# A change to a kernel

A Trainium2 kernel in raw Bass. Each change is traced through the code before it is run; then its result is given, and at the end why.

## The inputs

From the reference program:

~~~python
kernel_name = 'mk_conv_seq_d1_conv_nhwc192_r4_ff4c45'
~~~

The reference program's inputs, by name, type and shape:

~~~text
x: float32 [16, 56, 56, 48]
L0_conv_norm1_g: float32 [48]
L0_conv_norm1_b: float32 [48]
L0_conv_qkv_w: float32 [48, 144]
L0_conv_qkv_b: float32 [144]
L0_conv_rpb_table: float32 [169, 6]
L0_conv_proj_w: float32 [48, 48]
L0_conv_proj_b: float32 [48]
L0_conv_norm2_g: float32 [48]
L0_conv_norm2_b: float32 [48]
L0_conv_fc1_w: float32 [48, 192]
L0_conv_fc1_b: float32 [192]
L0_conv_fc2_w: float32 [192, 48]
L0_conv_fc2_b: float32 [48]
~~~

## The kernel

This version passes the check below.

~~~python
import numpy as np
import concourse.bass as bass
from concourse import mybir
from contextlib import ExitStack
B, H, W, C = 16, 56, 56, 48
WS, SS, NH = 7, 3, 6
N = WS * WS
HD = C // NH
HID = 4 * C
NWX = W // WS
EPS = 1e-5
UW = 16
UNITS = B * (H // WS) * NWX // UW
EDGE = UNITS - UNITS // (H // WS)
TOK = UW * N
CH = 7
PT = TOK // CH
HALF = TOK // 2
PAIRS = UW // 2
G, HP = 2, 3
GP = 64
AP_ = GP + N
FULL = 128
KQ = 32
KD = HP * HD
MROW = KQ + KD
HL = 2 * C + 1
COLS = HP * N
CP = HD + 1
SX, SWT = 4096.0, 64.0
SQ = 16.0
SB = SQ * SQ
SM = 4096.0
SV = 64.0
SO = 256.0
LOGP = 8 * float(np.log(2.0))
WQ = 0
WK = FULL
WV = 2 * FULL
WF1 = WV + C
WF1B = WF1 + FULL
WP = WF1B + 2 * FULL
WCOLS = WP + C
HTOK = 4 * PT
TLAG = 3
PLAG = 5
GW = HTOK + FULL - PT
def exists(u):
    return not isinstance(u, int) or 0 <= u < UNITS
def done(u):
    return min(max(u + 1, 0), UNITS) if isinstance(u, int) else u + 1
def wait(engine, semaphore, value):
    if not (isinstance(value, int) and value <= 0):
        engine.wait_ge(semaphore, value)
def t_pair(t, slot):
    return (t - 1, slot - TLAG) if slot >= TLAG else (t - 2, slot - TLAG + PAIRS)
def v_pair(t, slot):
    return (t - 1, slot - PLAG) if slot >= PLAG else (t - 2, slot - PLAG + PAIRS)
def lin_at(t, k):
    if not isinstance(t, int):
        return 6 * t + 1 + k
    return (4 * done(t) + (min(k, 4) if exists(t + 1) else 0) + done(t - 4) + (1 if k > 4 and exists(t - 3) else 0)
            + done(t - 1) + (1 if k > 5 and exists(t) else 0))
def swin_block_kernel(nc, x, weights, gains, shifts, w2, b2, rpb, headrow_d, grow_d, maskt, ident, onescol, out):
    f32, f16 = mybir.dt.float32, mybir.dt.float16
    ALU, ACT, AX = mybir.AluOpType, mybir.ActivationFunctionType, mybir.AxisListType
    ctx = ExitStack()
    with ctx:
        def sb(name, shape, dt, within=ctx):
            return within.enter_context(nc.sbuf_tensor(name, shape, dt))
        def sem(name):
            return ctx.enter_context(nc.semaphore(name))
        xres = sb("xres", [PT, UNITS, CH * C], f32)
        nmean = sb("nmean", [PT, CH], f32)
        xc = sb("xc", [PT, CH, C], f32)
        sq = sb("sq", [PT, CH, C], f32)
        ssum = sb("ssum", [PT, CH], f32)
        var = sb("var", [PT, CH], f32)
        rstd = sb("rstd", [PT, CH], f32)
        mhalf = sb("mhalf", [PT, CH], f32)
        xn = sb("xn", [PT, CH, C], f32)
        xtok = sb("xtok", [PT, CH, FULL], f16)
        wh = sb("wh", [HL, WCOLS], f16)
        wl = sb("wl", [HL, WCOLS], f16)
        w2h = sb("w2h", [128, 3, C], f16)
        w2l = sb("w2l", [128, 3, C], f16)
        b2t = sb("b2t", [PT, C], f32)
        idt = sb("idt", [FULL, FULL], f16)
        banks = [ctx.enter_context(nc.psum_tensor(f"bank{i}", [128, 512], f32)) for i in range(7)]
        psT = ctx.enter_context(nc.psum_tensor("psT", [128, 1024], f16))
        lin, sc, st, po = banks[0], banks[1:3], banks[3:5], banks[5:7]
        s_x = [sem(f"x_loaded{i}") for i in range(2)]
        s_const = sem("constants_loaded")
        s_prep = sem("weights_prepared")
        s_prep_p = sem("shift_products")
        s_link = sem("preparation_chain")
        s_sum = sem("sums_ready")
        s_mean = sem("mean_ready")
        s_xc = sem("centred")
        s_sq = sem("squared")
        s_var = sem("variance_ready")
        s_pow = sem("rstd_ready")
        s_xn = sem("normalized")
        s_xhi = sem("x_high_ready")
        s_xlo = sem("x_low_ready")
        s_xtp = sem("x_transposed")
        s_xT = sem("xT_ready")
        s_lin = sem("lin_full")
        s_linfree = sem("lin_free")
        s_high = sem("qk_high_ready")
        s_vhigh = sem("v_high_ready")
        s_sb = sem("score_operands_ready")
        s_tb = sem("tscore_operands_ready")
        s_qbh = sem("q_low_blocks_ready")
        s_s = sem("scores_full")
        s_max = sem("rowmax_ready")
        s_m16 = sem("m16_ready")
        s_mtp = sem("m_transposed")
        s_mT = sem("mT_ready")
        s_mrow = sem("m_rows_written")
        s_st = sem("tscores_full")
        s_exp = sem("probs_ready")
        s_pl = sem("probs_low_ready")
        s_pv = sem("pv_done")
        s_rsum = sem("rsum_ready")
        s_norm = sem("attention_normalized")
        s_ohi = sem("o_high_ready")
        s_olo = sem("o_low_ready")
        s_otp = sem("o_transposed")
        s_OT = sem("OT_ready")
        s_pads = sem("mlp_pads_ready")
        s_h = sem("hidden_full")
        s_g = sem("gelu_ready")
        s_gl = sem("gelu_low_ready")
        s_x1b = sem("x1_with_bias")
        s_y = sem("y_full")
        s_yo = sem("y_ready")
        s_store = [sem(f"stored{i}") for i in range(2)]
        NCONST = 16 * 14
        def x_of(u):
            return xres[:, bass.ds(u, 1), :].rearrange("p u (c n) -> p (u c) n", n=C)
        def ln_sum(dve, u):
            nc.vector.tensor_reduce(ssum[:, :], x_of(u), AX.X, ALU.add).then_inc(s_sum, 1)
        def ln_mean(dve, n):
            dve.wait_ge(s_sum, 2 * n - 1)
            nc.vector.tensor_scalar(nmean[:, :], ssum[:, :], -1.0 / C, None, ALU.mult).then_inc(s_mean, 1)
        def ln_centre(pool, u, n):
            pool.wait_ge(s_mean, n)
            nc.gpsimd.tensor_tensor(xc[:, :, :], x_of(u), nmean[:, :].unsqueeze(2).to_broadcast([PT, CH, C]),
                                    ALU.add).then_inc(s_xc, 1)
        def ln_square(act, n):
            act.wait_ge(s_xc, n)
            nc.scalar.activation(sq[:, :, :], xc[:, :, :], ACT.Square).then_inc(s_sq, 1)
        def ln_sum_squares(dve, n):
            dve.wait_ge(s_sq, n)
            nc.vector.tensor_reduce(ssum[:, :], sq[:, :, :], AX.X, ALU.add).then_inc(s_sum, 1)
        def ln_variance(dve, n):
            dve.wait_ge(s_sum, 2 * n)
            nc.vector.tensor_scalar(var[:, :], ssum[:, :], 1.0 / C, EPS, ALU.mult, ALU.add).then_inc(s_var, 1)
        def ln_rsqrt(pool, n):
            pool.wait_ge(s_var, n)
            nc.gpsimd.tensor_tensor(rstd[:, :], var[:, :], mhalf[:, :], ALU.pow).then_inc(s_pow, 1)
        def ln_scale(pool, n):
            pool.wait_ge(s_pow, n + 1)
            nc.gpsimd.tensor_tensor(xn[:, :, :], xc[:, :, :], rstd[:, :].unsqueeze(2).to_broadcast([PT, CH, C]),
                                    ALU.mult).then_inc(s_xn, 1)
        def ln_high(act, n):
            act.wait_ge(s_xn, n)
            wait(act, s_xtp, n - 1)
            nc.scalar.activation(xtok[:, :, 0:C], xn[:, :, :], ACT.Copy, scale=SX).then_inc(s_xhi, 1)
        def ln_low(dve, n):
            dve.wait_ge(s_xhi, n)
            nc.vector.scalar_tensor_tensor(xtok[:, :, C:2 * C], xn[:, :, :], SX, xtok[:, :, 0:C],
                                           ALU.mult, ALU.subtract).then_inc(s_xlo, 1)
        def x_transposes(pe, n):
            pe.wait_ge(s_xlo, n)
            for c in range(CH):
                i = nc.tensor.transpose(psT[:, c * PT:(c + 1) * PT], xtok[:, c, :], idt[0:PT, 0:PT])
            i.then_inc(s_xtp, 1)
        actx = ExitStack()
        ctx.enter_context(actx)
        def sba(name, shape, dt):
            return sb(name, shape, dt, actx)
        w32 = sba("w32", [HL, WCOLS], f32)
        gain = sba("gain", [2 * C, 2], f32)
        shift = sba("shift", [C, 2, HL], f32)
        w2f = sba("w2f", [128, 3, C], f32)
        rpb32 = sba("rpb32", [AP_, 2, COLS], f32)
        mask32 = sba("mask32", [AP_, 4, COLS], f32)
        bs_h = sba("bs_h", [AP_, 4, COLS], f16)
        bt_h = sba("bt_h", [AP_, 4, COLS], f16)
        bt_l = sba("bt_l", [AP_, 4, COLS], f16)
        headrow = sba("headrow", [FULL, HP], f32)
        grow = sba("grow", [FULL, G], f32)
        xT = [sba(f"xT{i}", [HL, UW, GP], f16) for i in range(2)]
        QA = [sba(f"QA{i}", [FULL, UW, N], f16) for i in range(2)]
        KA = [sba(f"KA{i}", [FULL, UW, N], f16) for i in range(2)]
        QB = [sba(f"QB{i}", [FULL, UW, N], f16) for i in range(2)]
        QAg = [sba(f"QAg{i}", [FULL, UW, G, GP], f16) for i in range(2)]
        KAh = [sba(f"KAh{i}", [FULL, HP, UW, N], f16) for i in range(2)]
        KAg = [sba(f"KAg{i}", [FULL, UW, G, GP], f16) for i in range(2)]
        QAh = [sba(f"QAh{i}", [FULL, HP, UW, N], f16) for i in range(2)]
        QBh = [sba(f"QBh{i}", [FULL, HP, UW, N], f16) for i in range(2)]
        Vh = [sba(f"Vh{i}", [AP_, 2, PAIRS, HP, G * CP], f16) for i in range(2)]
        Vl = [sba(f"Vl{i}", [AP_, 2, PAIRS, HP, G * CP], f16) for i in range(2)]
        rowmax = sba("rowmax", [AP_, UW, HP], f32)
        m16 = sba("m16", [AP_, FULL], f16)
        mT = sba("mT", [HP * UW, AP_], f16)
        p32 = [sba(f"p32_{i}", [AP_, 2, HP, N], f32) for i in range(4)]
        ph = [sba(f"ph{i}", [AP_, HP, 2, GP], f16) for i in range(4)]
        pl = [sba(f"pl{i}", [AP_, HP, 2, GP], f16) for i in range(4)]
        rsum = sba("rsum", [AP_, 2, 4 * HP * 2 * G], f32)
        on = sba("on", [AP_, PAIRS, C], f32)
        otok = sba("otok", [AP_, PAIRS, FULL], f16)
        OT = sba("OT", [HL, TOK + FULL - PT], f16)
        def v_src(w, g):
            return lin[w * GP:w * GP + N, 0:PAIRS * C].rearrange("p (a g d) -> p a g d", g=G, d=HD)[:, :, g, :]
        def v_dst(V, par, w, g):
            return V[par][g * GP:g * GP + N, w, :, :, g * CP:g * CP + HD].rearrange("p a h d -> p (a h) d")
        def attention_phase(e, step):
            for t in range(-2, TLAG):
                step(t, t % 2, False)
            with e.Fori(3, EDGE - 2, 2) as i:
                step(i, 1, False)
                step(i + 1, 0, False)
            for t in range(EDGE - 1, EDGE + 2):
                step(t, t % 2, False)
            with e.Fori(EDGE + 2, UNITS - 3, 2) as i:
                step(i, 0, True)
                step(i + 1, 1, True)
            for t in range(UNITS - 2, UNITS + 3):
                step(t, t % 2, True)
        def wrapped(u, late):
            return u >= EDGE if isinstance(u, int) else late
        block = actx.enter_context(nc.Block())
        @block.sync
        def _(sp):
            for dst, src in ((w32, weights), (gain, gains), (shift, shifts), (w2f, w2), (b2t, b2), (rpb32, rpb),
                             (mask32, maskt), (idt, ident), (headrow, headrow_d), (grow, grow_d), (Vh[0], onescol[0]),
                             (Vh[1], onescol[0]), (Vl[0], onescol[1]), (Vl[1], onescol[1])):
                sp.dma_start(dst[:], src).then_inc(s_const, 16)
            def load(u, par):
                wait(sp, s_x[par], 8 * (u - par))
                sp.dma_start(xres[:, bass.ds(u, 1), :], x[bass.ds(u, 1), :, :].rearrange("u p n -> p u n")).then_inc(s_x[par], 16)
            for u in range(3):
                load(u, u % 2)
            def step(t, par, late):
                if exists(t + 5) and not late:
                    load(t + 5, 1 - par)
                if isinstance(t, int) and t == EDGE + 1:
                    load(t + 6, par)
                if exists(t - 1):
                    sp.wait_ge(s_mT, done(t - 1))
                    sp.wait_ge(s_qbh, done(t - 1))
                    for g in range(G):
                        sp.dma_start(QBh[1 - par][MROW + g:MROW + g + 1, :, :, :].rearrange("o a w n -> o (a w) n"),
                                     mT[:, g * GP:g * GP + N]).then_inc(s_mrow, 16)
            attention_phase(sp, step)
        @block.gpsimd
        def _(pool):
            nc.gpsimd.memset(mhalf[:, :], -0.5).then_inc(s_pow, 1)
            pool.wait_ge(s_pow, 1)
            pool.wait_ge(s_prep, 1)
            def step(t, par, late):
                def low(u, p):
                    pool.wait_ge(s_exp, PAIRS * u + p + 1)
                    nc.gpsimd.tensor_tensor(pl[p % 4][:, :, :, 0:N].rearrange("p a w n -> p w a n"), p32[p % 4][:, :, :, :],
                                            ph[p % 4][:, :, :, 0:N].rearrange("p a w n -> p w a n"),
                                            ALU.subtract).then_inc(s_pl, 1)
                for s in range(PAIRS):
                    u, p = t_pair(t, s)
                    if exists(u):
                        low(u, p)
                    if exists(t + 2):
                        if s == 1:
                            ln_centre(pool, t + 2, t + 3)
                        if s == 3:
                            ln_rsqrt(pool, t + 3)
                        if s == 4:
                            ln_scale(pool, t + 3)
                    if exists(t) and s >= 5:
                        hp = s - 5
                        dst, src = QBh[par][:, hp, :, :], QB[par]
                        lo = 0
                        if hp == 0:
                            pool.wait_ge(s_linfree, lin_at(t, 0))
                            nc.gpsimd.tensor_tensor(dst[:, 0, :], src[:, 0, :], headrow[:, 0:1].to_broadcast([FULL, N]),
                                                    ALU.mult)
                            lo = 1
                        i = nc.gpsimd.tensor_scalar(dst[:, lo:UW, :].rearrange("p w n -> p (w n)"),
                                                    src[:, lo:UW, :].rearrange("p w n -> p (w n)"),
                                                    headrow[:, hp:hp + 1], 1.0, ALU.mult, ALU.mult)
                        if hp == HP - 1:
                            i.then_inc(s_qbh, 1)
            attention_phase(pool, step)
        @block.scalar
        def _(act):
            act.wait_ge(s_prep, 1)
            def step(t, par, late):
                def qk_high(j):
                    dst = (KA, QA)[j // 2][1 - par][:, 8 * (j % 2):8 * (j % 2) + 8, :].rearrange("p w n -> p (w n)")
                    act.wait_ge(s_lin, lin_at(t, j) + 1)
                    if j == 0:
                        wait(act, s_tb, 4 * done(t - 1))
                    nc.scalar.activation(dst, lin[:, 0:HALF], ACT.Copy, scale=SQ / (SX * SWT)).then_inc(s_high, 1)
                def v_high():
                    act.wait_ge(s_lin, lin_at(t, 5) + 1)
                    wait(act, s_pv, PAIRS * done(t - 2))
                    for w in range(2):
                        for g in range(G):
                            i = nc.scalar.activation(v_dst(Vh, par, w, g), v_src(w, g), ACT.Copy, scale=SV / (SX * SWT))
                    i.then_inc(s_vhigh, 1)
                def exp(u, p):
                    act.wait_ge(s_st, PAIRS * u + p + 1)
                    wait(act, s_pv, PAIRS * u + p - 3)
                    src = st[p % 2][0:AP_, 0:2 * COLS].rearrange("p (w a n) -> p w a n", w=2, n=N)
                    nc.scalar.activation(ph[p % 4][:, :, :, 0:N].rearrange("p a w n -> p w a n"), src, ACT.Exp,
                                         scale=1.0 / SB)
                    nc.scalar.activation(p32[p % 4][:, :, :, :], src, ACT.Exp, scale=1.0 / SB).then_inc(s_exp, 1)
                for s in range(PAIRS):
                    if exists(t + 1) and 1 <= s < 5:
                        qk_high(s - 1)
                    if exists(t) and s == 6:
                        v_high()
                    u, p = t_pair(t, s)
                    if exists(u):
                        exp(u, p)
                    if exists(t - 3) and s == 1:
                        act.wait_ge(s_otp, done(t - 3))
                        nc.scalar.activation(OT[:, 0:TOK].rearrange("p (w n) -> p w n", n=N),
                                             psT[0:HL, :].rearrange("p (w n) -> p w n", n=GP)[:, :, 0:N],
                                             ACT.Copy).then_inc(s_OT, 1)
                    if exists(t + 2) and s == 2:
                        ln_square(act, t + 3)
                    if exists(t) and s in (3, 4):
                        if s == 3:
                            wait(act, s_st, PAIRS * done(t - 2))
                        nc.scalar.activation(QAh[par][:, s - 2, :, :], QA[par][:, :, :], ACT.Copy,
                                             scale=headrow[:, s - 2:s - 1]).then_inc(s_tb, 1)
                    if exists(t + 2) and s == 6:
                        ln_high(act, t + 3)
                    if exists(t - 2) and s == 6:
                        act.wait_ge(s_norm, 2 * done(t - 2))
                        nc.scalar.activation(otok[:, :, 0:C], on[:, :, :], ACT.Copy).then_inc(s_ohi, 1)
                    if exists(t + 2) and s == 7:
                        act.wait_ge(s_xtp, done(t + 2))
                        nc.scalar.activation(xT[par][:, :, 0:N], psT[0:HL, 0:TOK].rearrange("p (w n) -> p w n", n=N),
                                             ACT.Copy).then_inc(s_xT, 1)
            attention_phase(act, step)
        @block.tensor
        def _(pe):
            pe.wait_ge(s_const, NCONST)
            nc.tensor.matmul(banks[0][0:HL, 0:WF1], shift[:, 0, :], w32[0:C, 0:WF1], start=True, stop=True).then_inc(s_prep_p, 1)
            nc.tensor.matmul(banks[1][0:HL, 0:WP - WF1], shift[:, 1, :], w32[0:C, WF1:WP], start=True, stop=True)\
              .then_inc(s_prep_p, 1)
            pe.wait_ge(s_prep, 1)
            def step(t, par, late):
                def lin_free(k):
                    wait(pe, s_linfree, lin_at(t, k))
                def qk_piece(j):
                    col = (WK, WQ)[j // 2]
                    if j == 0:
                        pe.wait_ge(s_xT, done(t + 1))
                    lin_free(j)
                    tok = xT[1 - par][:, 8 * (j % 2):8 * (j % 2) + 8, 0:N]
                    nc.tensor.matmul(lin[:, 0:HALF], wh[:, col:col + FULL], tok, start=True, stop=False)
                    nc.tensor.matmul(lin[:, 0:HALF], wl[:, col:col + FULL], tok, start=False, stop=True).then_inc(s_lin, 1)
                def v_piece():
                    lin_free(5)
                    for p in range(PAIRS):
                        tok = xT[par][:, 2 * p:2 * p + 2, :].rearrange("p w n -> p (w n)")
                        dst = lin[:, p * C:(p + 1) * C]
                        nc.tensor.matmul(dst, tok, wh[:, WV:WV + C], start=True, stop=False)
                        i = nc.tensor.matmul(dst, tok, wl[:, WV:WV + C], start=False, stop=True)
                    i.then_inc(s_lin, 1)
                def bias_pair(bank, table, in_last_strip, p, start):
                    kind = 2 * in_last_strip
                    if p % 4 == 3:
                        src = table[:, kind:kind + 2, :]
                    else:
                        src = table[:, kind:kind + 1, :].to_broadcast([AP_, 2, COLS])
                    nc.tensor.matmul(bank[:, 0:2 * COLS].rearrange("p (w n) -> p w n", w=2), idt[0:AP_, :], src,
                                     start=start, stop=False, skip_group_check=True)
                def scores(p):
                    bank = sc[p % 2]
                    if p == 0:
                        pe.wait_ge(s_sb, done(t))
                    wait(pe, s_max, PAIRS * t + p - 1)
                    bias_pair(bank, bs_h, wrapped(t, late), p, True)
                    for w in range(2):
                        i = nc.tensor.matmul(bank[:, w * COLS:(w + 1) * COLS],
                                             QAg[par][:, 2 * p + w, :, :].rearrange("p g n -> p (g n)"),
                                             KAh[par][:, :, 2 * p + w, :], start=False, stop=True, skip_group_check=True)
                    i.then_inc(s_s, 1)
                def t_scores(u, upar, p):
                    bank = st[p % 2]
                    if p == 0:
                        pe.wait_ge(s_tb, 4 * done(u))
                        pe.wait_ge(s_mrow, 16 * G * done(u))
                    wait(pe, s_exp, PAIRS * u + p - 1)
                    bias_pair(bank, bt_h, wrapped(u, late), p, True)
                    bias_pair(bank, bt_l, wrapped(u, late), p, False)
                    for w in range(2):
                        for q in (QAh, QBh):
                            i = nc.tensor.matmul(bank[:, w * COLS:(w + 1) * COLS],
                                                 KAg[upar][:, 2 * p + w, :, :].rearrange("p g n -> p (g n)"),
                                                 q[upar][:, :, 2 * p + w, :], start=False, stop=True, skip_group_check=True)
                    i.then_inc(s_st, 1)
                def pv(u, upar, p):
                    pe.wait_ge(s_pl, PAIRS * u + p + 1)
                    if p == 0:
                        pe.wait_ge(s_linfree, lin_at(t, 0))
                    if p % 4 == 0:
                        wait(pe, s_norm, 2 * (u - 1) + p // 4 + 1)
                    for hp in range(HP):
                        at = (p % 4 * HP + hp) * 2 * G * CP
                        dst = po[p // 4][:, at:at + 2 * G * CP].rearrange("p (w n) -> p w n", w=2)
                        for k, (pr, v) in enumerate(((ph, Vh), (ph, Vl), (pl, Vh))):
                            i = nc.tensor.matmul(dst, pr[p % 4][:, hp, :, :].rearrange("p w n -> p (w n)"),
                                                 v[upar][:, :, p, hp, :], start=(k == 0), stop=(k == 2))
                    i.then_inc(s_pv, 1)
                for s in range(PAIRS):
                    if exists(t):
                        scores(s)
                    u, p = t_pair(t, s)
                    if exists(u):
                        t_scores(u, 1 - par if s >= TLAG else par, p)
                    if exists(t - 1) and s == 0:
                        pe.wait_ge(s_m16, done(t - 1))
                        pe.wait_ge(s_xT, done(t + 1))
                        nc.tensor.transpose(psT[:, 0:AP_], m16[:, :], idt[0:AP_, 0:AP_]).then_inc(s_mtp, 1)
                    if exists(t - 3) and s == 1:
                        pe.wait_ge(s_olo, done(t - 3))
                        pe.wait_ge(s_mT, done(t - 1))
                        for k in range(PAIRS):
                            i = nc.tensor.transpose(psT[:, k * FULL:k * FULL + AP_], otok[:, k, :], idt[0:AP_, 0:AP_])
                        i.then_inc(s_otp, 1)
                    u, p = v_pair(t, s)
                    if exists(u):
                        pv(u, 1 - par if s >= PLAG else par, p)
                    if exists(t + 1) and s < 4:
                        qk_piece(s)
                    if exists(t - 3) and s == 4:
                        pe.wait_ge(s_OT, done(t - 3))
                        lin_free(4)
                        for c in range(CH):
                            tok = OT[:, c * PT:c * PT + FULL]
                            dst = lin[:, c * C:(c + 1) * C]
                            nc.tensor.matmul(dst, tok, wh[:, WP:WP + C], start=True, stop=False)
                            i = nc.tensor.matmul(dst, tok, wl[:, WP:WP + C], start=False, stop=True)
                        i.then_inc(s_lin, 1)
                    if exists(t) and s == 5:
                        v_piece()
                    if exists(t + 2) and s == 7:
                        wait(pe, s_mT, done(t - 1))
                        wait(pe, s_OT, done(t - 3))
                        x_transposes(pe, t + 3)
            attention_phase(pe, step)
        @block.vector
        def _(dve):
            chain = [0]
            def link(i):
                chain[0] += 1
                i.then_inc(s_link, 1)
                dve.wait_ge(s_link, chain[0])
            for k in (*QAg, *KAg):
                nc.vector.memset(k[:, :, :, :], 0.0)
            for k in xT:
                nc.vector.memset(k[:, :, :], 0.0)
            nc.vector.memset(xtok[:, :, 2 * C:HL], SX)
            nc.vector.memset(xtok[:, :, HL:FULL], 0.0)
            nc.vector.memset(otok[:, :, 2 * C:HL], SO)
            nc.vector.memset(otok[:, :, HL:FULL], 0.0)
            nc.vector.memset(on[:, :, :], 0.0)
            nc.vector.memset(OT[:, TOK:TOK + FULL - PT], 0.0)
            for k in (*ph, *pl):
                nc.vector.memset(k[:, :, :, N:GP], 1.0)
            nc.vector.memset(m16[:, :], 0.0)
            dve.wait_ge(s_const, NCONST)
            dve.wait_ge(s_prep_p, 2)
            row = w32[2 * C:HL, :]
            link(nc.vector.tensor_tensor(row[:, 0:WF1], row[:, 0:WF1], banks[0][2 * C:HL, 0:WF1], ALU.add))
            link(nc.vector.tensor_tensor(row[:, WF1:WP], row[:, WF1:WP], banks[1][2 * C:HL, 0:WP - WF1], ALU.add))
            link(nc.vector.tensor_scalar(w32[0:2 * C, 0:WF1], w32[0:2 * C, 0:WF1], gain[:, 0:1], None, ALU.mult))
            link(nc.vector.tensor_scalar(w32[0:2 * C, WF1:WP], w32[0:2 * C, WF1:WP], gain[:, 1:2], None, ALU.mult))
            link(nc.vector.tensor_scalar(w32[:, WQ:WQ + FULL], w32[:, WQ:WQ + FULL], float(HD ** -0.5), None, ALU.mult))
            link(nc.vector.tensor_scalar(wh[:, :], w32[:, :], SWT, None, ALU.mult))
            link(nc.vector.scalar_tensor_tensor(wl[:, :], w32[:, :], SWT, wh[:, :], ALU.mult, ALU.subtract))
            link(nc.vector.tensor_scalar(w2h[:, :, :], w2f[:, :, :], SWT, None, ALU.mult))
            f = "p a n -> p (a n)"
            link(nc.vector.scalar_tensor_tensor(w2l[:, :, :].rearrange(f), w2f[:, :, :].rearrange(f), SWT,
                                                w2h[:, :, :].rearrange(f), ALU.mult, ALU.subtract))
            for k, (hi, lo) in enumerate(((bs_h, None), (bt_h, bt_l))):
                for a in range(4):
                    both = p32[a][:, 0, :, :].rearrange(f)
                    link(nc.vector.tensor_tensor(both, mask32[:, a, :], rpb32[:, k, :], ALU.add))
                    link(nc.vector.tensor_scalar(hi[:, a, :], both, SB, None, ALU.mult))
                    if lo is not None:
                        link(nc.vector.scalar_tensor_tensor(lo[:, a, :], both, SB, hi[:, a, :], ALU.mult, ALU.subtract))
            nc.vector.memset(rowmax[:, :, :], 0.0).then_inc(s_prep, 1)
            flat = "p w n -> p (w n)"
            def step(t, par, late):
                new = 1 - par
                def k_low(j):
                    dve.wait_ge(s_high, 4 * done(t) + j + 1)
                    part = KA[new][GP:FULL, 8 * j:8 * j + 8, :].rearrange(flat)
                    nc.vector.scalar_tensor_tensor(part, lin[GP:FULL, 0:HALF], SQ / (SX * SWT), part,
                                                   ALU.mult, ALU.subtract).then_inc(s_linfree, 1)
                def q_low(j):
                    dve.wait_ge(s_high, 4 * done(t) + j + 3)
                    if j == 0:
                        wait(dve, s_qbh, done(t - 1))
                    nc.vector.scalar_tensor_tensor(QB[new][:, 8 * j:8 * j + 8, :].rearrange(flat), lin[:, 0:HALF],
                                                   SQ / (SX * SWT), QA[new][:, 8 * j:8 * j + 8, :].rearrange(flat),
                                                   ALU.mult, ALU.subtract).then_inc(s_linfree, 1)
                def v_low():
                    dve.wait_ge(s_vhigh, done(t))
                    for w in range(2):
                        for g in range(G):
                            i = nc.vector.scalar_tensor_tensor(v_dst(Vl, par, w, g), v_src(w, g), SV / (SX * SWT),
                                                               v_dst(Vh, par, w, g), ALU.mult, ALU.subtract)
                    i.then_inc(s_linfree, 1)
                def blocks(dst, src, rows, k):
                    return nc.vector.tensor_scalar(dst, src[:, :, :], rows[:, k:k + 1], None, ALU.mult)
                def rmax(p):
                    dve.wait_ge(s_s, PAIRS * t + p + 1)
                    if p == 0:
                        wait(dve, s_m16, done(t - 1))
                    nc.vector.tensor_reduce(rowmax[:, 2 * p:2 * p + 2, :],
                                            sc[p % 2][0:AP_, 0:2 * COLS].rearrange("p (a n) -> p a n", n=N),
                                            AX.X, ALU.max).then_inc(s_max, 1)
                def invert_sums(b):
                    dve.wait_ge(s_pv, PAIRS * (t - 2) + 4 * b + 4)
                    sums = po[b][0:AP_, 0:4 * HP * 2 * G * CP].rearrange("p (a d) -> p a d", d=CP)[:, :, HD]
                    nc.vector.reciprocal(rsum[:, b, :], sums).then_inc(s_rsum, 1)
                def normalize(b):
                    dve.wait_ge(s_rsum, 2 * (t - 2) + b + 1)
                    for w in range(2):
                        r = slice(w * GP, w * GP + N)
                        o = po[b][r, 0:4 * HP * 2 * G * CP].rearrange("p (a w g d) -> p a w g d", w=2, g=G, d=CP)[:, :, w, :, :]
                        dst = on[r, 4 * b:4 * b + 4, :].rearrange("p a (h g d) -> p (a h) g d", g=G, d=HD)
                        rs = rsum[r, b, :].rearrange("p (a w g) -> p a w g", w=2, g=G)[:, :, w, :]
                        i = nc.vector.tensor_tensor(dst, o[:, :, :, 0:HD], rs.unsqueeze(3).to_broadcast([N, 4 * HP, G, HD]),
                                                    ALU.mult)
                    i.then_inc(s_norm, 1)
                for s in range(PAIRS):
                    if exists(t + 2) and s == 0:
                        dve.wait_ge(s_x[par], 8 * (t + 2 - par) + 16)
                        ln_sum(dve, t + 2)
                    if exists(t + 2) and s == 3:
                        ln_sum_squares(dve, t + 3)
                    if exists(t - 2) and s in (2, 6):
                        invert_sums(s // 4)
                    if exists(t):
                        rmax(s)
                    if exists(t + 2) and s == 0:
                        ln_mean(dve, t + 3)
                    if exists(t + 2) and s == 3:
                        ln_variance(dve, t + 3)
                    if exists(t + 1):
                        if s == 1 or s == 2:
                            k_low(s - 1)
                        if s == 3 or s == 4:
                            q_low(s - 3)
                        if s == 3:
                            dve.wait_ge(s_linfree, lin_at(t, 1) + 1)
                            for hp in (0, 1):
                                blocks(KAh[new][:, hp, :, :], KA[new], headrow, hp)
                        if s == 4:
                            blocks(KAh[new][:, 2, :, :], KA[new], headrow, 2)
                            dve.wait_ge(s_high, 4 * done(t + 1))
                            for g in range(G):
                                i = blocks(QAg[new][:, :, g, 0:N], QA[new], grow, g)
                            i.then_inc(s_sb, 1)
                    if exists(t - 1) and s == 0:
                        dve.wait_ge(s_mtp, done(t - 1))
                        wait(dve, s_mrow, 16 * G * done(t - 2))
                        nc.vector.tensor_copy(mT[:, :], psT[0:HP * UW, 0:AP_]).then_inc(s_mT, 1)
                    if exists(t - 2) and s == 2:
                        normalize(0)
                    if exists(t - 3) and s == 5:
                        dve.wait_ge(s_lin, lin_at(t, 4) + 1)
                        y = lin[0:PT, 0:CH * C].rearrange("p (c n) -> p c n", n=C)
                        nc.vector.scalar_tensor_tensor(x_of(t - 3), y, 1.0 / (SO * SWT), x_of(t - 3),
                                                       ALU.mult, ALU.add).then_inc(s_linfree, 1)
                    if exists(t) and s == 5:
                        wait(dve, s_st, PAIRS * done(t - 2))
                        for g in range(G):
                            i = blocks(KAg[par][:, :, g, 0:N], KA[par], grow, g)
                        i.then_inc(s_tb, 1)
                    if exists(t - 2) and s == 6:
                        normalize(1)
                    if exists(t) and s == 6:
                        blocks(QAh[par][:, 0, :, :], QA[par], headrow, 0).then_inc(s_tb, 1)
                    if exists(t + 2) and s == 7:
                        ln_low(dve, t + 3)
                    if exists(t) and s == 7:
                        v_low()
                    if exists(t) and s == 7:
                        dve.wait_ge(s_max, PAIRS * done(t))
                        nc.vector.tensor_scalar(m16[:, 0:HP * UW].rearrange("p (a w) -> p a w", a=HP),
                                                rowmax[:, :, :].rearrange("p w a -> p a w"), -1.0 / SM, LOGP * SB / SM,
                                                ALU.mult, ALU.add).then_inc(s_m16, 1)
                    if exists(t - 2) and s == 7:
                        dve.wait_ge(s_ohi, done(t - 2))
                        nc.vector.tensor_tensor(otok[:, :, C:2 * C], on[:, :, :], otok[:, :, 0:C],
                                                ALU.subtract).then_inc(s_olo, 1)
            attention_phase(dve, step)
        actx.close()
        hT = sb("hT", [HL, TOK], f16)
        gel = sb("gel", [128, 3, HTOK], f32)
        gh = [sb(f"gh{i}", [128, 3, GW], f16) for i in range(2)]
        gl = [sb(f"gl{i}", [128, 3, GW], f16) for i in range(2)]
        ybuf = [sb(f"ybuf{i}", [PT, CH * C], f32) for i in range(2)]
        def mlp_phase(e, step):
            for t in range(-2, 4):
                step(t, t % 2)
            with e.Fori(4, UNITS - 3, 2) as i:
                step(i, 0)
                step(i + 1, 1)
            for t in range(UNITS - 2, UNITS + 1):
                step(t, t % 2)
        block = ctx.enter_context(nc.Block())
        @block.sync
        def _(sp):
            def step(t, par):
                if exists(t - 1):
                    sp.wait_ge(s_yo, done(t - 1))
                    sp.dma_start(out[bass.ds(t - 1, 1), :, :].rearrange("u p n -> p (u n)"),
                                 ybuf[1 - par][:, :]).then_inc(s_store[1 - par], 16)
            mlp_phase(sp, step)
            for par in range(2):
                sp.wait_ge(s_store[par], 16 * UNITS // 2)
        @block.gpsimd
        def _(pool):
            def step(t, par):
                if exists(t + 2):
                    n = t + 3 + UNITS
                    ln_centre(pool, t + 2, n)
                    nc.gpsimd.tensor_tensor(x_of(t + 2), x_of(t + 2), b2t[:, :].unsqueeze(1).to_broadcast([PT, CH, C]),
                                            ALU.add).then_inc(s_x1b, 1)
                    ln_rsqrt(pool, n)
                    ln_scale(pool, n)
            mlp_phase(pool, step)
        @block.scalar
        def _(act):
            def step(t, par):
                def gelu(k):
                    act.wait_ge(s_h, 3 * t + k + 1)
                    wait(act, s_gl, 3 * (t - 1) + k + 1)
                    hb = banks[3 * par + k]
                    cols = HTOK if k == 0 else 3 * PT
                    if k == 0:
                        wait(act, s_y, t - 1)
                    for dst in (gh[par], gel):
                        i = nc.scalar.activation(dst[:, k, 0:cols], hb[:, 0:cols], ACT.Gelu, scale=1.0 / (SX * SWT))
                        if k == 2:
                            i = nc.scalar.activation(dst[0:64, k, cols:HTOK], hb[0:64, cols:HTOK], ACT.Gelu,
                                                     scale=1.0 / (SX * SWT))
                    i.then_inc(s_g, 1)
                n = t + 3 + UNITS
                if exists(t):
                    if isinstance(t, int) and t == 0:
                        act.wait_ge(s_pads, 1)
                    gelu(0)
                if exists(t + 2):
                    ln_square(act, n)
                if exists(t + 1):
                    act.wait_ge(s_xtp, n - 1)
                    nc.scalar.activation(hT[:, :], psT[0:HL, 0:TOK], ACT.Copy).then_inc(s_xT, 1)
                if exists(t):
                    gelu(1)
                    gelu(2)
                if exists(t + 2):
                    ln_high(act, n)
            mlp_phase(act, step)
        @block.tensor
        def _(pe):
            def step(t, par):
                if exists(t):
                    pe.wait_ge(s_xT, t + 1 + UNITS)
                    wait(pe, s_g, 3 * (t - 1))
                    for k in range(2):
                        lo, hi = (0, HTOK) if k == 0 else (HTOK, TOK)
                        dst = banks[3 * par + k][:, 0:hi - lo]
                        nc.tensor.matmul(dst, wh[:, WF1:WF1 + FULL], hT[:, lo:hi], start=True, stop=False)
                        nc.tensor.matmul(dst, wl[:, WF1:WF1 + FULL], hT[:, lo:hi], start=False, stop=True).then_inc(s_h, 1)
                    for k in range(2):
                        lo, hi = (0, HTOK) if k == 0 else (HTOK, TOK)
                        col = WF1B + k * FULL
                        for m, wt in enumerate((wh, wl)):
                            i = nc.tensor.matmul(banks[3 * par + 2][:, 0:hi - lo], wt[:, col:col + FULL], hT[:, lo:hi],
                                                 start=(k == 0 and m == 0), stop=(k == 1 and m == 1), skip_group_check=True)
                    i.then_inc(s_h, 1)
                if exists(t + 1):
                    pe.wait_ge(s_xT, t + 1 + UNITS)
                    x_transposes(pe, t + 2 + UNITS)
                if exists(t - 1):
                    pe.wait_ge(s_gl, 3 * t)
                    wait(pe, s_yo, t - 1)
                    for c in range(CH):
                        k, at = c // 4, (c % 4) * PT
                        dst = banks[6][:, c * C:(c + 1) * C]
                        terms = [(a[1 - par], r, wt, j) for r, j in ((k, 0), (2, 1 + k))
                                 for a, wt in ((gh, w2h), (gh, w2l), (gl, w2h))]
                        for m, (a, r, wt, j) in enumerate(terms):
                            i = nc.tensor.matmul(dst, a[:, r, at:at + FULL], wt[:, j, :], start=(m == 0), stop=(m == 5))
                    i.then_inc(s_y, 1)
            mlp_phase(pe, step)
        @block.vector
        def _(dve):
            nc.vector.memset(gel[64:128, 2, 3 * PT:HTOK], 0.0)
            for k in (*gh, *gl):
                i = nc.vector.memset(k[:, :, :], 0.0)
            i.then_inc(s_pads, 1)
            def step(t, par):
                def split(k):
                    dve.wait_ge(s_g, 3 * t + k + 1)
                    cols = 3 * PT if k == 1 else HTOK
                    nc.vector.tensor_tensor(gl[par][:, k, 0:cols], gel[:, k, 0:cols], gh[par][:, k, 0:cols],
                                            ALU.subtract).then_inc(s_gl, 1)
                n = t + 3 + UNITS
                if exists(t + 1):
                    ln_low(dve, n - 1)
                if exists(t + 2):
                    ln_sum(dve, t + 2)
                    ln_mean(dve, n)
                if exists(t):
                    split(0)
                if exists(t + 2):
                    ln_sum_squares(dve, n)
                if exists(t):
                    split(1)
                if exists(t + 2):
                    ln_variance(dve, n)
                if exists(t):
                    split(2)
                if exists(t - 1):
                    dve.wait_ge(s_y, done(t - 1))
                    dve.wait_ge(s_x1b, done(t - 1))
                    wait(dve, s_store[1 - par], 8 * (t - 1 - (1 - par)))
                    nc.vector.scalar_tensor_tensor(ybuf[1 - par][:, :].rearrange("p (c n) -> p c n", n=C),
                                                   banks[6][0:PT, 0:CH * C].rearrange("p (c n) -> p c n", n=C),
                                                   1.0 / SWT, x_of(t - 1), ALU.mult, ALU.add).then_inc(s_yo, 1)
            mlp_phase(dve, step)
def _windows(x):
    x = np.roll(x, (-SS, -SS), axis=(1, 2)).reshape(B, H // WS, WS, NWX, WS, C)
    x = x.transpose(1, 0, 3, 2, 4, 5).reshape(UNITS, CH, PT, C)
    return np.ascontiguousarray(x.transpose(0, 2, 1, 3)).reshape(UNITS, PT, CH * C)
def _image(y):
    y = y.reshape(UNITS, PT, CH, C).transpose(0, 2, 1, 3).reshape(H // WS, B, NWX, WS, WS, C)
    y = y.transpose(1, 0, 3, 2, 4, 5).reshape(B, H, W, C)
    return np.ascontiguousarray(np.roll(y, (SS, SS), axis=(1, 2)))
def _weights(qkv_w, qkv_b, proj_w, proj_b, fc1_w, fc1_b):
    def stack(w, b):
        return np.concatenate([w, w, b[None]], axis=0)
    qkv = stack(qkv_w, qkv_b)
    w = np.zeros((HL, WCOLS), np.float32)
    for k, at in enumerate((WQ, WK)):
        cols = qkv[:, k * C:(k + 1) * C].reshape(HL, HP, G, HD)
        for quadrant in range(4):
            c = at + quadrant * KQ
            w[:, c:c + KD] = cols[:, :, quadrant % 2, :].reshape(HL, KD)
    w[2 * C, WK + MROW:WK + MROW + G] = SM / SQ
    w[:, WV:WV + C] = qkv[:, 2 * C:3 * C]
    fc1 = stack(fc1_w, fc1_b)
    w[:, WF1:WF1 + 128] = fc1[:, 0:128]
    w[:, WF1B:WF1B + 64] = fc1[:, 128:HID]
    w[:, WF1B + FULL + 64:WF1B + 2 * FULL] = fc1[:, 128:HID]
    w[:, WP:WP + C] = stack(proj_w, proj_b)
    return w
def _position_bias(table):
    i = np.arange(N)
    r, c = i // WS, i % WS
    at = (r[:, None] - r[None, :] + WS - 1) * (2 * WS - 1) + (c[:, None] - c[None, :] + WS - 1)
    out = np.zeros((AP_, 2, HP, N), np.float32)
    for g in range(G):
        for hp in range(HP):
            m = table[:, 2 * hp + g][at]
            out[g * GP:g * GP + N, 0, hp] = m
            out[g * GP:g * GP + N, 1, hp] = m.T
    return out.reshape(AP_, 2, COLS)
def _window_mask():
    out = np.zeros((AP_, 4, HP, N), np.float32)
    i = np.arange(N)
    for kind in range(4):
        row = (i // WS >= WS - SS) if kind // 2 else np.zeros(N, bool)
        col = (i % WS >= WS - SS) if kind % 2 else np.zeros(N, bool)
        region = 2 * row + col
        m = np.where(region[:, None] != region[None, :], -100.0, 0.0)
        for g in range(G):
            out[g * GP:g * GP + N, kind] = m[:, None, :]
    return out.reshape(AP_, 4, COLS)
def kernel(**inputs):
    import concourse.bacc as bacc
    from concourse.bass_utils import run_bass_kernel_spmd
    p = {k.replace("L0_conv_", ""): np.asarray(v) for k, v in inputs.items()}
    shifts = np.zeros((C, 2, HL), np.float32)
    shifts[:, 0, 2 * C] = p["norm1_b"]
    shifts[:, 1, 2 * C] = p["norm2_b"]
    gains = np.stack([np.concatenate([p[k]] * 2) for k in ("norm1_g", "norm2_g")], axis=1)
    headrow = np.zeros((FULL, HP), np.float32)
    grow = np.zeros((FULL, G), np.float32)
    for quadrant in range(4):
        for hp in range(HP):
            headrow[quadrant * KQ + hp * HD:quadrant * KQ + (hp + 1) * HD, hp] = 1.0
        grow[quadrant * KQ:quadrant * KQ + KD, quadrant % 2] = 1.0
    for g in range(G):
        grow[MROW + g, g] = 1.0
    w2 = np.zeros((128, 3, C), np.float32)
    w2[:, 0] = p["fc2_w"][0:128]
    for k in range(2):
        w2[64 * k:64 * k + 64, 1 + k] = p["fc2_w"][128:HID]
    onescol = np.zeros((2, AP_, 2, PAIRS, HP, G, CP), np.float16)
    for g in range(G):
        onescol[0, g * GP:g * GP + N, :, :, :, g, HD] = SV / SO
    arrays = {
        "x": _windows(p["x"]),
        "weights": _weights(p["qkv_w"], p["qkv_b"], p["proj_w"], p["proj_b"], p["fc1_w"], p["fc1_b"]),
        "gains": gains,
        "shifts": shifts,
        "w2": w2,
        "b2": np.ascontiguousarray(np.broadcast_to(p["fc2_b"], (PT, C))),
        "rpb": _position_bias(p["rpb_table"]),
        "headrow": headrow,
        "grow": grow,
        "maskt": _window_mask(),
        "ident": np.eye(128, dtype=np.float16),
        "onescol": onescol.reshape(2, AP_, 2, PAIRS, HP, G * CP),
    }
    nc = bacc.Bacc("TRN2", target_bir_lowering=False, num_devices=1)
    args = [nc.dram_tensor(f"in_{k}", a.shape, mybir.dt.from_np(a.dtype), kind="ExternalInput").ap()
            for k, a in arrays.items()]
    out = nc.dram_tensor("out_y", (UNITS, PT, CH * C), mybir.dt.float32, kind="ExternalOutput").ap()
    swin_block_kernel(nc, *args, out)
    r = run_bass_kernel_spmd(nc, [{f"in_{k}": a for k, a in arrays.items()}], core_ids=[0])
    return _image(r.results[0]["out_y"])
~~~

## The check

Each version is built for the chip and then run in the instruction-level simulator with its race detector on. The run must end, and the outputs must be finite and agree with the reference within bounds. A version can fail by a data race, a semaphore race, a deadlock, NaN or inf, wrong values, a read of memory that it has not written, or a refusal by the build. The simulator fills memory that was never written with NaN and refuses most reads of bytes that still belong to an earlier tile.

## Change 1, to the kernel above

~~~diff
--- before.py
+++ after.py
@@ -72,9 +72,10 @@
             return ctx.enter_context(nc.semaphore(name))
         xres = sb("xres", [PT, UNITS, CH * C], f32)
         nmean = sb("nmean", [PT, CH], f32)
-        xc = sb("xc", [PT, CH, C], f32)
+        xc = [sb(f"xc{i}", [PT, CH, C], f32) for i in range(2)]
         sq = sb("sq", [PT, CH, C], f32)
         ssum = sb("ssum", [PT, CH], f32)
+        sqsum = sb("sqsum", [PT, CH], f32)
         var = sb("var", [PT, CH], f32)
         rstd = sb("rstd", [PT, CH], f32)
         mhalf = sb("mhalf", [PT, CH], f32)
@@ -144,25 +145,27 @@
         def ln_mean(dve, n):
             dve.wait_ge(s_sum, 2 * n - 1)
             nc.vector.tensor_scalar(nmean[:, :], ssum[:, :], -1.0 / C, None, ALU.mult).then_inc(s_mean, 1)
-        def ln_centre(pool, u, n):
+        def ln_centre(pool, u, par, n):
             pool.wait_ge(s_mean, n)
-            nc.gpsimd.tensor_tensor(xc[:, :, :], x_of(u), nmean[:, :].unsqueeze(2).to_broadcast([PT, CH, C]),
+            nc.gpsimd.tensor_tensor(xc[par][:, :, :], x_of(u), nmean[:, :].unsqueeze(2).to_broadcast([PT, CH, C]),
                                     ALU.add).then_inc(s_xc, 1)
-        def ln_square(act, n):
+        def ln_square(act, par, n):
             act.wait_ge(s_xc, n)
-            nc.scalar.activation(sq[:, :, :], xc[:, :, :], ACT.Square).then_inc(s_sq, 1)
+            nc.scalar.activation(sq[:, :, :], xc[par][:, :, :], ACT.Square).then_inc(s_sq, 1)
         def ln_sum_squares(dve, n):
             dve.wait_ge(s_sq, n)
-            nc.vector.tensor_reduce(ssum[:, :], sq[:, :, :], AX.X, ALU.add).then_inc(s_sum, 1)
+            wait(dve, s_var, n - 1)
+            nc.vector.tensor_reduce(sqsum[:, :], sq[:, :, :], AX.X, ALU.add).then_inc(s_sum, 1)
         def ln_variance(dve, n):
             dve.wait_ge(s_sum, 2 * n)
-            nc.vector.tensor_scalar(var[:, :], ssum[:, :], 1.0 / C, EPS, ALU.mult, ALU.add).then_inc(s_var, 1)
+            nc.vector.tensor_scalar(var[:, :], sqsum[:, :], 1.0 / C, EPS, ALU.mult, ALU.add).then_inc(s_var, 1)
         def ln_rsqrt(pool, n):
+            wait(pool, s_xn, n - 1)
             pool.wait_ge(s_var, n)
             nc.gpsimd.tensor_tensor(rstd[:, :], var[:, :], mhalf[:, :], ALU.pow).then_inc(s_pow, 1)
-        def ln_scale(pool, n):
+        def ln_scale(pool, par, n):
             pool.wait_ge(s_pow, n + 1)
-            nc.gpsimd.tensor_tensor(xn[:, :, :], xc[:, :, :], rstd[:, :].unsqueeze(2).to_broadcast([PT, CH, C]),
+            nc.gpsimd.tensor_tensor(xn[:, :, :], xc[par][:, :, :], rstd[:, :].unsqueeze(2).to_broadcast([PT, CH, C]),
                                     ALU.mult).then_inc(s_xn, 1)
         def ln_high(act, n):
             act.wait_ge(s_xn, n)
@@ -273,11 +276,11 @@
                         low(u, p)
                     if exists(t + 2):
                         if s == 1:
-                            ln_centre(pool, t + 2, t + 3)
+                            ln_centre(pool, t + 2, par, t + 3)
                         if s == 3:
                             ln_rsqrt(pool, t + 3)
                         if s == 4:
-                            ln_scale(pool, t + 3)
+                            ln_scale(pool, par, t + 3)
                     if exists(t) and s >= 5:
                         hp = s - 5
                         dst, src = QBh[par][:, hp, :, :], QB[par]
@@ -331,7 +334,7 @@
                                              psT[0:HL, :].rearrange("p (w n) -> p w n", n=GP)[:, :, 0:N],
                                              ACT.Copy).then_inc(s_OT, 1)
                     if exists(t + 2) and s == 2:
-                        ln_square(act, t + 3)
+                        ln_square(act, par, t + 3)
                     if exists(t) and s in (3, 4):
                         if s == 3:
                             wait(act, s_st, PAIRS * done(t - 2))
@@ -613,12 +616,12 @@
         gl = [sb(f"gl{i}", [128, 3, GW], f16) for i in range(2)]
         ybuf = [sb(f"ybuf{i}", [PT, CH * C], f32) for i in range(2)]
         def mlp_phase(e, step):
-            for t in range(-2, 4):
+            for t in range(-3, 3):
                 step(t, t % 2)
-            with e.Fori(4, UNITS - 3, 2) as i:
-                step(i, 0)
-                step(i + 1, 1)
-            for t in range(UNITS - 2, UNITS + 1):
+            with e.Fori(3, UNITS - 4, 2) as i:
+                step(i, 1)
+                step(i + 1, 0)
+            for t in range(UNITS - 3, UNITS + 1):
                 step(t, t % 2)
         block = ctx.enter_context(nc.Block())
         @block.sync
@@ -634,13 +637,15 @@
         @block.gpsimd
         def _(pool):
             def step(t, par):
+                n = t + 4 + UNITS
+                if exists(t + 3):
+                    ln_centre(pool, t + 3, 1 - par, n)
                 if exists(t + 2):
-                    n = t + 3 + UNITS
-                    ln_centre(pool, t + 2, n)
-                    nc.gpsimd.tensor_tensor(x_of(t + 2), x_of(t + 2), b2t[:, :].unsqueeze(1).to_broadcast([PT, CH, C]),
+                    ln_rsqrt(pool, n - 1)
+                    ln_scale(pool, par, n - 1)
+                if exists(t + 3):
+                    nc.gpsimd.tensor_tensor(x_of(t + 3), x_of(t + 3), b2t[:, :].unsqueeze(1).to_broadcast([PT, CH, C]),
                                             ALU.add).then_inc(s_x1b, 1)
-                    ln_rsqrt(pool, n)
-                    ln_scale(pool, n)
             mlp_phase(pool, step)
         @block.scalar
         def _(act):
@@ -658,21 +663,22 @@
                             i = nc.scalar.activation(dst[0:64, k, cols:HTOK], hb[0:64, cols:HTOK], ACT.Gelu,
                                                      scale=1.0 / (SX * SWT))
                     i.then_inc(s_g, 1)
-                n = t + 3 + UNITS
+                n = t + 4 + UNITS
                 if exists(t):
                     if isinstance(t, int) and t == 0:
                         act.wait_ge(s_pads, 1)
                     gelu(0)
-                if exists(t + 2):
-                    ln_square(act, n)
+                if exists(t + 3):
+                    ln_square(act, 1 - par, n)
+                if exists(t):
+                    gelu(1)
                 if exists(t + 1):
-                    act.wait_ge(s_xtp, n - 1)
+                    act.wait_ge(s_xtp, n - 2)
                     nc.scalar.activation(hT[:, :], psT[0:HL, 0:TOK], ACT.Copy).then_inc(s_xT, 1)
                 if exists(t):
-                    gelu(1)
                     gelu(2)
                 if exists(t + 2):
-                    ln_high(act, n)
+                    ln_high(act, n - 1)
             mlp_phase(act, step)
         @block.tensor
         def _(pe):
@@ -719,19 +725,20 @@
                     cols = 3 * PT if k == 1 else HTOK
                     nc.vector.tensor_tensor(gl[par][:, k, 0:cols], gel[:, k, 0:cols], gh[par][:, k, 0:cols],
                                             ALU.subtract).then_inc(s_gl, 1)
-                n = t + 3 + UNITS
+                n = t + 4 + UNITS
                 if exists(t + 1):
-                    ln_low(dve, n - 1)
-                if exists(t + 2):
-                    ln_sum(dve, t + 2)
+                    ln_low(dve, n - 2)
+                if exists(t + 3):
+                    ln_sum(dve, t + 3)
                     ln_mean(dve, n)
                 if exists(t):
                     split(0)
-                if exists(t + 2):
+                if exists(t + 3):
                     ln_sum_squares(dve, n)
                 if exists(t):
                     split(1)
-                if exists(t + 2):
+                if exists(t + 3):
+                    dve.wait_ge(s_pow, n)
                     ln_variance(dve, n)
                 if exists(t):
                     split(2)
~~~

### Trace

1. The hunks in the diff's order.
- Allocation: `xc` becomes two buffers of [112, 7, 48] f32; `sqsum` [112, 7] f32 is added.
- LayerNorm helpers: `ln_centre`, `ln_square` and `ln_scale` take `par`; the square sums go to `sqsum`; `ln_sum_squares` gains a wait on `s_var` n-1 and `ln_rsqrt` one on `s_xn` n-1.
- Attention GpSimd and ScalarE calls pass `par`.
- `mlp_phase`: trips start at -3, with the dynamic loop from 3.
- MLP GpSimd: centring runs for unit t+3, rsqrt and scale for unit t+2, and the b2 add for t+3 comes last.
- MLP ScalarE: square for t+3, the `hT` copy after `gelu(1)`, `ln_high(n - 1)`.
- MLP VectorE: sum, mean, squares and variance for t+3, `ln_low(n - 2)`, and a new `dve.wait_ge(s_pow, n)`.

2. Space. Persistent bytes per partition were about 95,976 (`xres` alone 86,016). The attention scope adds about 11,380 for tables, 58,112 for the Q, K and xT blocks and 24,002 for the rest, giving 189,470. The change adds 1344 + 28, reaching 190,842. The Trainium skill's SBUF page gives about 208 KiB usable, 212,992 bytes. It fits.

3. Trips. UNITS = 64. `range(-3, 3)` gives -3..2; `Fori(3, 60, 2)` takes i = 3, 5, ..., 59 and so covers 3..60; `range(61, 65)` gives 61..64. Nothing is skipped or repeated. In the dynamic loop t+3 reaches 63 at most, and i is odd with par 1, matching `t % 2`. The t = 0 wait on `s_pads` stays in the static prologue.

4. Numbering. At t = -3, n = -3+4+64 = 65 for unit 0, following 64 attention norms. At t = -2, `n - 1` = 65 for scale and `ln_high`; at t = -1, `n - 2` = 65 for `ln_low` and the `s_xtp` wait, and TensorE calls `x_transposes(pe, t + 2 + UNITS)` = 65. All agree.

5. `xc` halves. In attention unit t+2 uses `xc[par]` in all three calls. In the MLP unit t+3 is centred and squared in `xc[1 - par]`, and one step later scaled from `xc[par]`, with par flipped: the same half. Unit 0 at t = -3 (par 1) uses half 0; at t = -2 (par 0) it scales half 0. Every read finds its own unit's write.

6. Are `ssum` and `nmean` safe across norms? `ln_sum(n+1)` follows `ln_sum_squares(n)`, which has waited for `s_sq` n. That needed `s_xc` n, which needed `s_mean` n, so the old mean has been computed and used. For `sq`, square n+1 needs `s_mean` n+1, whose instruction waited `s_sum` >= 2n+1, and the 2n-th increment is squares n. These close.

7. `sqsum`, `var` and `rstd`. `wait(dve, s_var, n - 1)` guards `sqsum`. `s_pow` begins at 1 from the memset, so `wait_ge(s_pow, n)` means rsqrt n-1 has finished and `var` may be rewritten. In attention, `s_xc` n comes from GpSimd after scale n-1 waited `s_pow` n, so the missing wait there costs nothing. `wait(pool, s_xn, n - 1)` covers `rstd`.

8. Can the new waits lock? In MLP step t, rsqrt n-1 needs `s_var` n-1, from VectorE step t-1, and `s_xn` n-2, from GpSimd step t-1. Centre n ahead of it needs `s_mean` n, issued by VectorE before the `s_pow` wait. No cycle. Moving the `hT` copy behind `gelu(1)` adds only the wait on `s_h` 3t+2, which TensorE supplies ahead of its transposes of that step.

9. `xn` is still one buffer. Scale n-1 in step t writes it; the previous contents, norm n-2, are read by `ln_high` n-2 (end of ScalarE step t-1) and `ln_low` n-2 (start of VectorE step t). Which wait stops the write from overtaking those reads? In a middle trip, t = 10, n = 78: GpSimd first executes `ln_centre(... n)`, with `pool.wait_ge(s_mean, 78)`. VectorE issues mean 78 in step 10 behind `ln_low(76)`, which waited `s_xhi` 76. The VectorE queue is strict FIFO, and mean 78 itself waits for the completed `ln_sum` that stands behind `ln_low(76)`. So scale 77 is held by the centring wait. In the steady state the reads are ordered.

10. The last trips lose that wait. At t = 60, unit 63 is centred with n = 128; GpSimd then runs rsqrt 127, scale 127 (unit 62) and the b2 add. At t = 61, t+3 = 64 does not exist, so no `ln_centre` runs, yet t+2 = 63 does. GpSimd goes straight to rsqrt 128 and scale 128.
- Its waits: `s_xn` >= 127, its own scale; `s_var` >= 128; then `s_pow` >= 129, its own rsqrt.
- Variance 128 is in VectorE step 60. `ln_low(127)` is in VectorE step 61, since n = 129 and n-2 = 127. It stands behind variance 128, so `s_var` 128 says nothing about it.
- `ln_high(127)` closes ScalarE step 60, after `gelu(2)`. The only ScalarE facts variance 128 implies are square 128 and, through `split(1)`, `gelu(1)` of unit 60. Both stand before the `hT` copy, `gelu(2)` and `ln_high(127)`.

11. Does another semaphore hold it? Variance 128 waits `s_pow` 128, which is GpSimd's rsqrt 127: no reader. `s_xhi`, `s_xlo` and `s_xtp` are not waited on by GpSimd. So scale 128 writes `xn[:, :, :]` while unit 62's `ln_high(127)` and `ln_low(127)` read the same bytes, with no order between them. The older order put variance n behind `ln_low` n-1 in the same VectorE step, which held scale n; the lag of one step removed that.

12. Is the overlap reachable? Once variance 128 fires, GpSimd has one 7-element pow and then the write. ScalarE at that point may still face the `hT` copy over 784 columns and four `gelu(2)` activations before `ln_high(127)`, and `ln_low` comes later still. The write can land first, so unit 62 could also receive unit 63's values.

13. The remaining places. The b2 add on `x_of(t + 3)` comes after centring, from t = -2 on with scale n-1's wait on `s_pow` n (rsqrt n-1, issued behind that centring) between them, and mean n already required `ln_sum` to complete. `s_x1b` reaches `done(t - 1)` steps earlier. `xc` reuse two norms later is ordered through `s_mean`, behind `ln_low` n-2. New operands are f32 SBUF tensors in unchanged instruction forms, legal on their engines.

14. Weighing. Building, space, counts and progress hold, and steady trips are ordered. The one fault is the epilogue at t = 61: scale 128 rewriting `xn` against two unordered readers of norm 127. The missing order exists on every schedule, and wrong values in unit 62 would only be its consequence, so a data race is the expected first failure.

Verdict before the run: it fails with a data race (chance of passing: 5 in 100).

### Result

The version failed with a data race.

~~~text
RaceCondition: Single-core race (core 0)
WRITE(xn) without proper synchronization with prior op READ(xn) which is DVE instruction #3114, but this WRITE is only synchronized with DVE instructions through #3111.
Prior Instruction I-7157 : DVE TensorScalarPtr wait:S[x_high_ready]>=127 out=[dt.float16@xtok_set+48:[[896, 112], [128, 7], [1, 48]]] in=[dt.float32@xn_set:[[336, 112], [1, 336]], 4096, dt.float16@xtok_set:[[896, 112], [128, 7], [1, 48]]] op0=AluOpType.mult reverse0=False op1=AluOpType.subtract reverse1=False apply_transpose=False is_tensor_scalar_addr=False is_scalar_tensor_tensor=True is_tensor_tensor_scan=False negate_second_output=False  update:S[x_low_ready]++1
Current Instruction I-6204 :  PL TensorTensor wait:S[rstd_ready]>=129 out=[dt.float32@xn_set:[[336, 112], [1, 336]]] in=[dt.float32@xc1_set:[[336, 112], [1, 336]], dt.float32@rstd_set:[[7, 112], [1, 7], [0, 48]]] op=AluOpType.mult  update:S[normalized]++1
~~~

## Trying a fix

Trace step 10 found this fault. The write is scale 128, waiting `rstd_ready` >= 129; the unfinished read is `ln_low(127)`, VectorE #3114, waiting `x_high_ready` >= 127, past the synchronized #3111. `ln_scale` needs `s_xlo` n-1, which also covers `ln_high` through `s_xhi`.

~~~diff
--- before.py
+++ after.py
@@ -165,4 +165,5 @@
             nc.gpsimd.tensor_tensor(rstd[:, :], var[:, :], mhalf[:, :], ALU.pow).then_inc(s_pow, 1)
         def ln_scale(pool, par, n):
+            wait(pool, s_xlo, n - 1)
             pool.wait_ge(s_pow, n + 1)
             nc.gpsimd.tensor_tensor(xn[:, :, :], xc[par][:, :, :], rstd[:, :].unsqueeze(2).to_broadcast([PT, CH, C]),
~~~

Scale 128 now waits for `ln_low` 127, whose own `s_xhi` wait covers `ln_high` 127, so both reads of `xn` end first. The main risk is a lock, but at t = 61 those reads need only scale 127 and earlier work, and in middle trips centring already implies the wait. For n = 1 the helper emits nothing. The next `s_xlo` increment follows scale n. A second race hidden by the first remains possible, though the rest of the lagged pipeline traces as ordered. Chance of passing: 88 in 100.

The patched version passed the check.

The run confirms that `wait(pool, s_xlo, n - 1)` orders the rewrite of `xn`; the patched version was not run on a chip. The patch cures the fault. Where centring already implies the wait, it adds no order; at t = 61 it adds the order that was missing. The lag of the change stays whole. No separate run tested the `ln_high` read, though `s_xhi` covers it.

## Why change 1 failed

The rule comes from the Trainium skill's overview: engines run independently, and only semaphores order their accesses, so the rewrite of a buffer must be ordered, by a wait or a chain of waits, after each of its readers on other engines. In the MLP of the kernel before the change, variance n stood behind `ln_low(n - 1)` in the same step, so `s_pow` n+1 covered that reader. With that order lost at t = 61, a chip could give unit 62 values of unit 63 (not run).

The trace in hindsight. Steps 9 to 11 decided it.

Step 2 is off in its sum: "95,976" recounts to 95,948 (86,016 + 9,932), so "189,470" should be 189,442 and "190,842" should be 190,814. The fit still holds. Step 8's "adds only the wait on `s_h` 3t+2" leaves out the other wait of `gelu(1)`, `s_gl` 3t-1; `split(1)` of VectorE step t-1 supplies it, so there is still no cycle.

The first run settles the question of step 11 for the VectorE read: no other wait orders scale 128 behind it. The ScalarE read of `ln_high(127)` is not named by the message; the patched version orders it too. Step 12's "one 7-element pow and then the write" is too short: variance 128 waits only for rsqrt 127, so scale 127 and the b2 add of step 60 may still stand ahead of that pow. Step 12's timing, and wrong values in unit 62, are not shown by a run.

To carry over. When a stage of a software pipeline is moved, list for each reused buffer (here `xn`) which wait or chain of waits orders its rewrite after the old readers, and recheck it in the first and last trips, where an `exists(...)` guard may drop the instruction that carried that wait.
